# A change to a kernel

A Trainium2 kernel in raw Bass. Each change is traced through the code before it is run; then its result is given, and at the end why.

## The inputs

From the reference program:

~~~python
kernel_name = 'mk_xattn_ffn_d1_seqx_r4_99e47b'
~~~

The reference program's inputs, by name, type and shape:

~~~text
x: float32 [8, 512, 256]
ctx_512: float32 [8, 1024, 128]
L0_xattn_Wk: float32 [256, 256]
L0_xattn_bk: float32 [256]
L0_xattn_Wq: float32 [256, 256]
L0_xattn_bq: float32 [256]
L0_xattn_Wv: float32 [256, 256]
L0_xattn_bv: float32 [256]
L0_xattn_Wck: float32 [128, 256]
L0_xattn_bck: float32 [256]
L0_xattn_Wcq: float32 [256, 256]
L0_xattn_bcq: float32 [256]
L0_xattn_Wcv: float32 [128, 256]
L0_xattn_bcv: float32 [256]
L0_xattn_Wp: float32 [256, 256]
L0_xattn_bp: float32 [256]
L0_ffn_gate_w: float32 [8, 256]
L0_ffn_ln_gamma: float32 [256]
L0_ffn_ln_beta: float32 [256]
L0_ffn_fc1s: float32 [8, 1024, 256]
L0_ffn_b1s: float32 [8, 1024]
L0_ffn_fc2s: float32 [8, 256, 1024]
L0_ffn_b2s: float32 [8, 256]
~~~

## The kernel

This version passes the check below. Parts that the changes do not touch are left out, as marked.

~~~python
import itertools
from collections import namedtuple
from contextlib import ExitStack
import concourse.bass as bass
from concourse import mybir
F32 = mybir.dt.float32
F32R = mybir.dt.float32r
BF16 = mybir.dt.bfloat16
I32 = mybir.dt.int32
U32 = mybir.dt.uint32
ALU = mybir.AluOpType
ACT = mybir.ActivationFunctionType
AX = mybir.AxisListType
P = 128
H, D = 16, 16
UH = 4
UNITS = H // UH
# ... lines 18 to 21 left out
SIDES = 2
SIDE = P // SIDES
MAX_ROWS = SIDE - SHIFT_ROWS
SCALE = float(D) ** -0.5
EPS = 1e-5
NEG = -1e30
LOWEST = -3e38
CROSS_IT = 8
# ... lines 30 to 39 left out
V_PIECES = ("v", "vc0", "vc1")
OUT_PIECES = ("out_cross", "out_self")
PROJ_PIECES = ("proj0", "proj1")
LATER = ("yT0", "yT1", *PROJ_PIECES, "zT0", "zT1", "gate")
COL = {"q": (0, 512), "qc": (512, 1024), "k": (1024, 1536), "kc0": (1536, 2048), "kc1": (2048, 2560)}
BIAS = {"q": 0, "qc": 1, "k": 2, "kc0": 3, "kc1": 3}
Q_COLS, K_COLS = 1024, 1536
# ... lines 47 to 70 left out
def pieces(first, last):
    return [(g, i, name, half) for (g, i), names in sorted(PLAN.items()) for name, half in names
            if exists(name, half, g, first, last)]
HALF_ORDER = tuple(tuple(name for _, names in sorted(PLAN.items()) for name, half in names
                         if name in HALF_PIECES and half == hf) for hf in range(2))
def pieces_at(first, last, g, i):
    return [piece for piece in pieces(first, last) if piece[:2] == (g, i)]
PROLOGUE = (("y0T0", 0), ("y0T1", 0), *((n, 0) for n in HALF_PIECES), *((n, 1) for n in HALF_PIECES),
            *((n, 0) for n in V_PIECES), ("shift", 0))
ALONE = PROLOGUE.index(("v", 0))
UNWEIGHTED = 2
WARM_UP = 6
PIECE_EVERY = 5
def piece_beside(a):
    n = ALONE + a // PIECE_EVERY
# ... lines 86 to 91 stand in the diff
Piece = namedtuple("Piece", "name half of unit number copies")
def copies(names):
    return sum(is_copied(name) for name in names)
def prologue_piece(n):
    name, half = PROLOGUE[n]
    return Piece(name, half, 0, 0, n, copies([name for name, _ in PROLOGUE[:n + 1]]))
def earlier(b, first, count):
    n = count([name for name, _ in PROLOGUE])
    if not first:
        n = n + count([p[2] for p in pieces(True, False)]) + (b - 1) * count([p[2] for p in pieces(False, False)])
    return n
def batch_piece(b, first, last, g, i, name, half):
    done = pieces(first, last)
    names = [p[2] for p in done[:done.index((g, i, name, half)) + 1]]
    if name == "shift":
        unit = UNITS * b + g + 1
    else:
        unit = UNITS * b + g - 1
    of = b - 1 if name in LATER else b if name in V_PIECES and half == 1 else b + 1
    return Piece(name, half, of, unit, earlier(b, first, len) + len(names) - 1,
                 earlier(b, first, copies) + copies(names))
def find_piece(b, first, last, name, half=0):
    return batch_piece(b, first, last, *next(p for p in pieces(first, last) if p[2:] == (name, half)))
# ... lines 115 to 121 stand in the diff
    order = []
    for g in range(UNITS):
        for i in range(ITS):
            order += [("score", g, i, 0, 1), ("score", g, i, 0, 0)]
            order += [("piece", *p) for p in pieces_at(False, False, g, i) if not by_vector(p[2])]
# ... lines 127 to 169 left out
def attention(nc, x, ctx_in, w, z_rows, out, parts_dram, shift_dram, s_all, x1, z_sb, ident, z_out, base_out):
    B, T, C = x.shape
    CC, TC = ctx_in.shape[1:]
    KT = C // P
    NT = T // P
    NC_T = TC // P
    E = w["fc1s"].shape[0]
    assert T == 512 and C == 2 * P and CC == P and NC_T == CROSS_IT and NT == SELF_ITS + 1
    with ExitStack() as stack:
        def sb(name, shape, dt=F32):
            return stack.enter_context(nc.sbuf_tensor(name, shape, dt))
        def ps(name, shape):
            return stack.enter_context(nc.psum_tensor(name, shape, F32))
        def sem(name):
            return stack.enter_context(nc.semaphore(name))
# ... lines 185 to 197 left out
        bias_v = sb("bias_v", [P, 3, KT])
# ... lines 199 to 201 left out
        y_sb = sb("y_sb", [P, NT, C])
        y_add = sb("y_add", [P, NT, UH, D])
        rden = sb("rden", [P, 2, NT, UH])
        yT = sb("yT", [P, KT, T])
        zT = sb("zT", [P, KT, T])
        th = sb("th", [P, NT, E])
        stats = sb("stats", [P, 2, NT, 6])
        mean_var = sb("mean_var", [P, 2, NT, 2])
        rstd = sb("rstd", [P, 2, NT])
        minus_half = sb("minus_half", [P, NT])
# ... lines 212 to 218 left out
        shift = sb("shift", [2 * UH * NT, 2, P], F32R)
# ... lines 220 to 222 left out
        consts = sem("consts")
        x_in = sem("x_in"); c_in = sem("c_in"); xr_in = sem("xr_in")
        stats_done = [sem("stats0_done"), sem("stats1_done")]
        mv_done = [sem("mv0_done"), sem("mv1_done")]
# ... lines 227 to 233 stand in the diff
        slot_in = [sem(f"slot_in{s}") for s in range(UNITS)]
        first_in = [sem(f"first_in{p}") for p in range(UH // SIDES)]; second_in = sem("second_in")
        shift_high = sem("shift_high"); shift_low = sem("shift_low")
        maxin_ready = sem("maxin_ready")
# ... lines 238 to 240 left out
        shift_in = [sem(f"shift_in{s}") for s in range(UNITS)]
# ... lines 242 to 247 left out
        y_part = sem("y_part"); y_done = sem("y_done")
# ... lines 249 to 255 left out
        def number_of(piece):
            order = HALF_PIECES if piece.of == 0 else HALF_ORDER[piece.half]
            return 2 * len(HALF_PIECES) * piece.of + len(HALF_PIECES) * piece.half + order.index(piece.name)
        def freed(piece):
            if piece.name == "shift":
                return shift_low, piece.unit + 1
            if piece.name in COL and piece.of > 0:
                return whole_done, number_of(piece) - 2 * len(HALF_PIECES) + 1
            if piece.name in COL:
                return low_done, number_of(piece) + 1
            if piece.name in OUT_PIECES:
# ... lines 267 to 273 stand in the diff
            return low_done, number_of(piece) + 1
        def bank_of(turn):
            if turn[0] == "max" or turn[0] == "piece" and by_vector(turn[3]):
                return bank_ps[:, SCORE_BANKS + RING_TURNS.index(turn) % RING]
            return bank_ps[:, SCORE_TURNS.index(turn) % SCORE_BANKS]
        def buffer(u, i, pair):
            return (ITS * u + i) % PROB_BUFFERS * 2 + pair
        def parts_of(piece):
            if piece.of == 0 and piece.half == 1:
# ... lines 283 to 295 left out
        def tokens(dram, n):
            return dram[n].rearrange("(t p) c -> p t c", p=P)
        @block.sync
        def _(sp):
            def load_tokens(n):
                sp.dma_start(x_sb[:], tokens(x, n)).then_inc(x_in, 16)
# ... lines 302 to 310 left out
            def load_rest():
# ... lines 312 to 319 left out
                sp.dma_start(gateT[:], w["gate_w"].rearrange("p (t e) -> p t e", t=KT)).then_inc(rest_in, 16)
# ... lines 321 to 329 left out
            def fill(slot, halves, scores=None):
                if scores is not None:
                    sp.wait_ge(scores_ready, scores)
                hf, at = slot // 2, slot % 2 * UH * D
# ... lines 334 to 336 left out
                for r in range(len(Q_PART)):
                    for side in range(SIDES):
                        rows = slice(SIDE * side + D * r, SIDE * side + D * r + D)
# ... lines 340 to 343 left out
            def fill_directly(slot, pair, of_q, landed):
                a, e = (0, Q_COLS) if of_q else (Q_COLS, Q_COLS + K_COLS)
                stack = q_stack if of_q else k_stack
                for r, part in enumerate(Q_PART if of_q else K_PART):
                    for side in range(SIDES):
                        at = D * (UH * slot + SIDES * pair + side)
# ... lines 350 to 352 left out
            def put_shift(slot, number):
                sp.wait_ge(shift_low, number + 1)
                sp.dma_start(shift_dram[slot % 2].rearrange("t (r q) -> r t q", q=P), shift[:].bitcast(F32))\
                    .then_inc(shift_out, 16)
                sp.wait_ge(shift_out, 16 * number + 16)
                rows = shift_dram[slot % 2].rearrange("t (h s n) -> s t h n", s=SIDES, n=Q_COLS)
# ... lines 359 to 361 left out
            def store_results(n, done):
                sp.wait_ge(expert_scores, done)
                sp.dma_start(tokens(z_rows, n), z_sb[:]).then_inc(z_out, 16)
                sp.wait_ge(base_done, done)
                sp.dma_start(tokens(out, n), x1[:]).then_inc(base_out, 16)
            def stored(batches):
                sp.wait_ge(z_out, 16 * batches)
                sp.wait_ge(base_out, 16 * batches)
            def load_residual(n):
                sp.dma_start(x1[:], tokens(x, n)).then_inc(xr_in, 16)
            def batch(b, first, last, more):
# ... lines 373 to 379 left out
                if not last:
                    sp.wait_ge(*freed(find_piece(b, first, last, "vc1", 1)))
                    load_context(b + 1)
                put_shift(1, 4 * b + 1)
                if more:
                    sp.wait_ge(*freed(find_piece(b, first, last, "y0T1")))
# ... lines 386 to 408 left out
            sp.wait_ge(*freed(prologue_piece(PROLOGUE.index(("qc", 0)))))
            fill_directly(0, 0, True, first_in[0])
            sp.wait_ge(*freed(prologue_piece(PROLOGUE.index(("kc1", 0)))))
# ... lines 412 to 420 left out
            for side in range(SIDES):
                rows = k_stack[SIDE * side + MAX_ROWS:SIDE * side + SIDE].rearrange("p s h n -> p (s h n)").bitcast(F32)
                sp.dma_start(rows.rearrange("p (c n) -> p c n", n=T),
                             ones_row[0:SHIFT_ROWS].unsqueeze(1).broadcast_to(
                                 [SHIFT_ROWS, UNITS * UH // SIDES * K_COLS // T, T])).then_inc(ones_in, 16)
            put_shift(0, 0)
            sp.wait_ge(*freed(prologue_piece(PROLOGUE.index(("y0T1", 0)))))
            load_tokens(1)
            fill(2, 2)
            fill(3, 2)
            batch(0, True, False, True)
            for b in range(1, MORE):
# ... lines 433 to 439 stand in the diff
        def self_span(t, at):
            return Span(t, t * P, 0, t * P, at, at + T - t * P)
        def score_spans(i):
# ... lines 443 to 451 left out
        def _(pe):
# ... lines 453 to 465 left out
            def values(b, g, i):
                u = UNITS * b + g
                if i < CROSS_IT:
                    pe.wait_ge(exp_done, N_EXP * u + UH * i + UH)
# ... lines 470 to 474 left out
                tiles = CROSS_IT if i < CROSS_IT else NT
# ... lines 476 to 481 left out
            def max_input(b, g, a, bank):
# ... lines 483 to 486 left out
                elif b == 0 and g == 1:
                    if a == 0:
                        pe.wait_ge(second_in, DIRECT * UH // SIDES)
# ... lines 490 to 510 left out
            def piece(piece, bank):
# ... lines 512 to 522 left out
                elif name in ("yT0", "yT1"):
                    pe.wait_ge(y_done, UNITS * b + UNITS)
# ... lines 525 to 529 left out
                elif name in ("zT0", "zT1"):
                    pe.wait_ge(ln_done[1], b + 1)
# ... lines 532 to 536 left out
                elif name in ("y0T0", "y0T1"):
                    pe.wait_ge(ln_done[0], b + 1)
# ... lines 539 to 553 left out
                mm.then_inc(piece_full, 1)
            def bank_free(b, first, last, turn):
# ... lines 556 to 564 left out
                elif user[0] == "score":
                    _, g, i, p, side = user
                    pe.wait_ge(exp_done, N_EXP * (UNITS * b + g - back) + UH * i + 2 * p + 2 - side)
                else:
                    pe.wait_ge(*freed(batch_piece(b, first, last, *user[1:])))
            def batch(b, first, last):
                for g in range(UNITS):
                    for i in range(ITS):
                        def maxima(n):
                            turn = ("max", g, i, n)
                            if used(turn, first, last):
                                u, a = max_place(b, g, i, n)
                                bank_free(b, first, last, turn)
                                max_input(u // UNITS, u % UNITS, a, bank_of(turn)).then_inc(maxin_ready, 1)
# ... lines 579 to 585 left out
                        for at in pieces_at(first, last, g, i):
                            bank_free(b, first, last, ("piece", *at))
                            if at[2:] in (("q", 0), ("qc", 0), ("k", 0)):
                                pe.wait_ge(*freed(find_piece(b, first, last, "y0T1")))
                            elif at[2] == "proj0":
                                pe.wait_ge(*freed(find_piece(b, first, last, "yT1")))
                            elif at[2] == "gate":
                                pe.wait_ge(*freed(find_piece(b, first, last, "zT1")))
# ... lines 594 to 600 left out
            def prologue_maxima(start, stop):
                for s in range(start, stop):
# ... lines 603 to 607 left out
                    if n is not None:
                        if n >= ALONE + SCORE_BANKS:
                            pe.wait_ge(*freed(prologue_piece(n - SCORE_BANKS)))
# ... lines 611 to 617 left out
            for n in range(ALONE):
                if n == UNWEIGHTED:
                    pe.wait_ge(weights_in, LOADS)
                    pe.wait_ge(*freed(prologue_piece(n - 1)))
                if n >= BANKS:
                    pe.wait_ge(*freed(prologue_piece(n - BANKS)))
                piece(prologue_piece(n), prologue_bank(n))
            pe.wait_ge(rest_in, REST)
            pe.wait_ge(*freed(prologue_piece(ALONE - 1)))
            prologue_maxima(0, N_A)
            n = len(PROLOGUE) - 1
            pe.wait_ge(*freed(prologue_piece(n - 1)))
            piece(prologue_piece(n), prologue_bank(n))
            prologue_maxima(N_A, LEAD)
            pe.wait_ge(*freed(prologue_piece(n)))
            pe.wait_ge(ones_in, 16 * SIDES)
            batch(0, True, False)
            for b in range(1, B - 1):
                batch(b, False, False)
            batch(B - 1, False, True)
            for i in range(ITS - BEHIND, ITS):
                values(B - 1, UNITS - 1, i)
            pe.wait_ge(exp_done, N_EXP * UNITS * B)
            for n, (name, _) in enumerate(EPILOGUE):
                if n >= SCORE_BANKS:
                    pe.wait_ge(*freed(epilogue_piece(B - 1, n - SCORE_BANKS)))
                if name == "proj0":
                    pe.wait_ge(*freed(epilogue_piece(B - 1, EPILOGUE.index(("yT1", 0)))))
                elif name == "gate":
                    pe.wait_ge(*freed(epilogue_piece(B - 1, EPILOGUE.index(("zT1", 0)))))
                piece(epilogue_piece(B - 1, n), epilogue_bank(n))
                if name in MEANWHILE:
                    multiply_ones(MEANWHILE[name])
        @block.scalar
        def _(act):
            def exp_pair(b, g, i, p):
                u = UNITS * b + g
# ... lines 655 to 657 left out
                for side in (1, 0):
                    act.wait_ge(scores_ready, N_EXP * u + UH * i + 2 * p + 2 - side)
# ... lines 660 to 662 left out
            def copy_out(b, g, s):
                u = UNITS * b + g
                act.wait_ge(pv_done, ITS * u + (ITS if s else CROSS_IT))
                if s == 0 and u > 0:
                    act.wait_ge(y_part, 2 * u - 1)
                elif s == 1:
                    act.wait_ge(y_part, 2 * u)
                nc.scalar.copy(u_sb[:, s, :], out_ps[:]).then_inc(u_ready, 1)
# ... lines 671 to 677 stand in the diff
                    act.wait_ge(shift_out, 16 * unit)
                    nc.scalar.mul(shift[:, 0, :], bank[0:2 * UH * NT, 0:P], -1.0).then_inc(shift_high, 1)
                elif name in ("yT0", "yT1"):
                    nc.scalar.activation(yT[:, c, :], bank[:], ACT.Identity, bias=bias_v[:, 2, c:c + 1])\
                        .then_inc(copied, 1)
                elif name in ("zT0", "zT1", "y0T0", "y0T1"):
                    dst = (y0T if name[0] == "y" else zT)[:, c, :]
                    nc.scalar.copy(dst, bank[:]).then_inc(copied, 1)
                elif name == "gate":
                    nc.scalar.activation(th[:].rearrange("p t e -> p (t e)"), bank[:, 0:NT * E], ACT.Tanh)\
                        .then_inc(copied, 1)
# ... lines 689 to 698 left out
                else:
                    v = (v_self if name == "v" else v_cross)[:, hf, NT * c:NT * c + NT, :, 0:D]
                    nc.scalar.copy(v, bank[:].rearrange("p (t h d) -> p t h d", t=NT, d=D)).then_inc(copied, 1)
# ... lines 702 to 730 left out
        def _(dve):
            def maximum(b, g, a, bank):
# ... lines 733 to 737 left out
                dst = (chunk_max[:, h * NT + qt, chunk:chunk + 1] if kind == "cross"
                       else row_max[:, g % 2, h, 0, qt:qt + 1])
                dve.wait_ge(maxin_ready, N_A * u + a + 1)
                if kind == "cross":
                    nc.vector.tensor_reduce(dst, bank[:, 0:n], AX.X, ALU.max).then_inc(max_done, 1)
                else:
                    dve.sem_inc(diagonal_seen, 1)
                    nc.vector.tensor_tensor_reduce(masked[:, a % 2, 0:n], bank[:, 0:n], causal[:, T - n:T], 1.0, LOWEST,
                                                   ALU.add, ALU.max, dst).then_inc(max_done, 1)
            def finish_maxima(b, g):
                u = UNITS * b + g
                dve.wait_ge(max_done, N_A * u + N_A)
                nc.vector.tensor_reduce(row_max[:, g % 2, :, 1, :], chunk_max[:].rearrange("p (h t) c -> p h t c", h=UH),
# ... lines 751 to 760 stand in the diff
                for t in range(NT):
# ... lines 762 to 773 stand in the diff
                if name in OUT_PIECES:
                    s = OUT_PIECES.index(name)
                    g = unit % UNITS
                    sums = bank[:].rearrange("p (t h d) -> p t h d", t=NT, h=UH)
                    nc.vector.reciprocal(rden[:, s], sums[:, :, :, D]).then_inc(rden_done, 1)
                    if s:
                        dve.wait_ge(y_done, unit)
                        y = y_add[:]
# ... lines 782 to 784 left out
                    nc.vector.tensor_tensor(y, sums[:, :, :, 0:D], rden[:, s].unsqueeze(3).broadcast_to([P, NT, UH, D]),
                                            ALU.mult).then_inc(y_part, 1)
                else:
                    c = PROJ_PIECES.index(name)
                    dve.wait_ge(xb_done, b + 1)
                    rows = x1[:, 2 * c:2 * c + 2, :].rearrange("p t c -> p (t c)")
                    nc.vector.tensor_tensor(rows, bank[:], rows, ALU.add).then_inc(proj_added, 1)
            def low_half(piece, bank):
                name, hf = piece.name, piece.half
                dve.wait_ge(high_done, number_of(piece) + 1)
                nc.vector.scalar_tensor_tensor(
                    out=parts_of(piece)[:, 1], in0=bank[:], scalar=bias[:, BIAS[name], hf:hf + 1],
                    in1=parts_of(piece)[:, 0], op0=ALU.add, op1=ALU.subtract).then_inc(low_done, 1)
            def low_shift(piece, bank):
                dve.wait_ge(shift_high, piece.unit + 1)
# ... lines 800 to 805 stand in the diff
                nc.vector.tensor_scalar(s_all[:, :, bass.ds(b * NT, NT)], th[:].rearrange("p t e -> p e t"),
                                        1.0, 0.5, ALU.add, ALU.mult)
                nc.vector.tensor_scalar(z_sb[:, :, C:C + E], th[:], 1.0, 0.5, ALU.add, ALU.mult)\
                    .then_inc(expert_scores, 1)
            def piece(piece, bank):
                if by_vector(piece.name):
                    added(piece, bank)
                elif piece.name in COL and piece.of == 0:
                    low_half(piece, bank)
                elif piece.name == "shift":
# ... lines 816 to 821 stand in the diff
                        for n in range(A_AT[i]):
                            turn = ("max", g, i, n)
                            if n == ahead_of_pieces(i):
                                for at in pieces_at(first, last, g, i):
                                    piece(batch_piece(b, first, last, *at), bank_of(("piece", *at)))
                            if used(turn, first, last):
                                u, a = max_place(b, g, i, n)
                                maximum(u // UNITS, u % UNITS, a, bank_of(turn))
                                if a == N_A - 1:
                                    finish_maxima(u // UNITS, u % UNITS)
                        if (g, i) in TOKEN_STATS and more:
                            t = TOKEN_STATS[g, i]
                            dve.wait_ge(x_in, 16 * b + 48)
                            st = tile_stats(0, x_sb[:, t, :], t)
                            if t == NT - 1:
                                st.then_inc(stats_done[0], 1)
                                mean_and_var(0, b + 3)
                        if (g, i) in RESULT_STATS and not first:
                            t = RESULT_STATS[g, i]
                            dve.wait_ge(proj_added, 2 * b - 1 + t // 2)
                            st = tile_stats(1, x1[:, t, :], t)
                            if t == NT - 1:
                                st.then_inc(stats_done[1], 1)
# ... lines 845 to 859 left out
            nc.vector.tensor_tensor(bias_v[:, 2, :], bias_v[:, 0, :], bias_v[:, 1, :], ALU.add).then_inc(v_bias_done, 1)
# ... lines 861 to 869 left out
            for b in range(1, MORE):
                batch(b, False, False, True)
            batch(MORE, False, False, False)
# ... lines 873 to 900 stand in the diff
                pool.wait_ge(rstd_step[which], 2 * count)
                hold()
                for t in range(NT):
                    nz = nc.gpsimd.tensor_scalar(dst(t), src(t), mean_var[:, which, t, 0:1], rstd[:, which, t:t + 1],
                                                 ALU.subtract, ALU.mult)
                nz.then_inc(ln_done[which], 1)
            def residual(n):
                pool.wait_ge(xr_in, 16 * n + 16)
                for t in range(NT):
                    xb = nc.gpsimd.tensor_tensor(x1[:, t, :], x1[:, t, :], bias_p[:], ALU.add)
                xb.then_inc(xb_done, 1)
            def second_norm(n):
# ... lines 913 to 919 stand in the diff
                g = piece.unit % UNITS
                y = y_sb[:, :, g * UH * D:(g + 1) * UH * D]
                pool.wait_ge(*freed(piece))
                nc.gpsimd.tensor_tensor(y, y, y_add[:].rearrange("p t h d -> p t (h d)"), ALU.add).then_inc(y_done, 1)
            def split_halves(piece):
# ... lines 925 to 930 left out
                nc.gpsimd.tensor_tensor(parts[:, 1, a:e], parts[:, 1, a:e].bitcast(F32), parts[:, 0, a:e].bitcast(F32),
                                        ALU.subtract).then_inc(split_done, 1)
            def mask(b, g, i):
                u = UNITS * b + g
                for p in range(2):
                    pool.wait_ge(exp_done, N_EXP * u + UH * i + 2 * p + 2)
# ... lines 937 to 970 left out
            deviation(0, 1)
            pool.wait_ge(ln_done[0], 1)
            nc.gpsimd.memset(k_stack[:, 1:4].bitcast(F32), 0.0).then_inc(k_clear, 1)
            nc.gpsimd.memset(v_self[:], 1.0)
            nc.gpsimd.memset(v_cross[:], 1.0).then_inc(consts, 1)
            batch(0, True, False, True)
            for b in range(1, MORE):
# ... lines 978 to 987 stand in the diff
    BATCHES = z_rows.shape[0]
    K = NTOK // E
    TILES = NTOK // P
    KT, FT, NT = C // P, F // P, K // P
    assert C == 2 * P and K == 512
# ... lines 993 to 999 left out
    with ExitStack() as stack:
        def sb(name, shape, dt=F32):
            return stack.enter_context(nc.sbuf_tensor(name, shape, dt))
        def ps(name, shape):
            return stack.enter_context(nc.psum_tensor(name, shape, F32))
        def sem(name):
            return stack.enter_context(nc.semaphore(name))
# ... lines 1007 to 1010 left out
        rows = sb("rows", [P, NT, W_ROW])
        y = sb("y", [P, NT, C])
        yT = sb("ff_yT", [P, KT, K])
# ... lines 1014 to 1017 left out
        minus_half = sb("ff_minus_half", [P, NT])
# ... lines 1019 to 1021 left out
        iota = sb("iota", [P, P], BF16)
# ... lines 1023 to 1028 left out
        count = sb("count", [P, E])
        warm = sb("warm", [P, 512], BF16); minus_ones = sb("minus_ones", [P, P], BF16)
        chunk_from = sb("chunk_from", [P, NT + 1]); e_at = sb("e_at", [P, NT + 1, TILES]); e_sum = sb("e_sum", [P, TILES])
        above = sb("above", [P, E, TILES], BF16); tied = sb("tied", [P, E, TILES], BF16)
        chosen = sb("chosen", [P, E, TILES], BF16)
# ... lines 1034 to 1040 stand in the diff
        index_next = sb("index_next", [P, NT], I32); index = sb("index", [P, NT], I32)
        h_ps = ps("h_ps", [P, 2, K])
        o_ps = ps("o_ps", [P, 2, 512])
        transpose_ps = ps("transpose_ps", [P, 2, 512])
        count_ps = ps("count_ps", [P, E * TILES])
        list_ps = ps("list_ps", [P, 512])
        ahead_ps = o_ps[:, 0, 0:E * TILES]
        above_ps = o_ps[:, 1, 0:E * TILES]
# ... lines 1049 to 1058 left out
        list_step = sem("list_step"); onehot_ready = sem("onehot_ready"); onehot_used = sem("onehot_used")
        list_full = sem("list_full")
        rows_in = [sem(f"rows{t}_in") for t in range(NT)]; stats_done = sem("ff_stats_done"); mv_done = sem("ff_mv_done")
        rstd_step = sem("ff_rstd_step"); y_done = sem("ff_y_done")
# ... lines 1063 to 1068 left out
        def _(sp):
# ... lines 1070 to 1073 left out
            def load_b2(e):
                sp.dma_start(b2[:], w["b2s"][bass.ds(e, 1), :].broadcast_to([P, C])).then_inc(b2_in, 16)
            def expert(e, last):
                if not last:
                    sp.wait_ge(h_full, FT * e + FT)
                    load_w1(e + 1)
                    sp.wait_ge(o_biased, NT * e + NT)
# ... lines 1081 to 1086 stand in the diff
            sp.dma_start(b1T[:], w["b1s"]).then_inc(small_in, 16)
            for name, tile in (("ln_gamma", gamma), ("ln_beta", beta)):
                sp.dma_start(tile[:], w[name].rearrange("(t p) -> p t", p=P),
                             allow_slow_non_contiguous=True).then_inc(small_in, 16)
# ... lines 1091 to 1093 left out
        def _(pe):
            def item_y(e, k):
                n = KT * e + k
                if e > 0:
                    pe.wait_ge(item_free, n - 1)
                pe.wait_ge(y_done, e + 1)
                for t in range(NT):
                    mm = pe.transpose(transpose_ps[:, k, t * P:(t + 1) * P], y[:, t, k * P:(k + 1) * P], ident[:])
# ... lines 1102 to 1108 stand in the diff
            def expert(e, last):
                for f in range(FT):
                    if f == 0:
                        pe.wait_ge(w1_in, 16 * e + 16)
                    if f >= 2:
                        pe.wait_ge(h_done, FT * e + f - 1)
                    for k in range(KT):
                        if f == 0:
                            pe.wait_ge(item_free, KT * e + k + 1)
# ... lines 1118 to 1150 left out
            pe.transpose(low_ps, bottom_wide[:], ident[:]).then_inc(low_full, 1)
# ... lines 1152 to 1185 left out
        def _(dve):
            def item_y(e, k):
                dve.wait_ge(item_full, KT * e + k + 1)
                nc.vector.tensor_scalar(yT[:, k, :], transpose_ps[:, k], gamma[:, k:k + 1], beta[:, k:k + 1],
                                        ALU.mult, ALU.add).then_inc(item_free, 1)
            def list_head(e):
# ... lines 1192 to 1194 left out
                at = place[:, e, :]
# ... lines 1196 to 1201 left out
                nc.vector.tensor_tensor(e_col[:], e_at[:, 0:NT, :], e_at[:, 1:NT + 1, :], ALU.subtract).then_inc(list_step, 1)
                dve.wait_ge(list_step, s + 2)
                nc.vector.scalar_tensor_tensor(out=e_row[:], in0=e_sum[:], scalar=-float(P), in1=at,
                                               op0=ALU.mult, op1=ALU.add).then_inc(list_step, 1)
                dve.wait_ge(list_step, s + 3)
                for v in range(2):
                    st = nc.vector.tensor_tensor(e_rhs[:, :, v, :], e_col[:].rearrange("p c t -> p t c"),
                                                 token[:, v, :].unsqueeze(2).broadcast_to([P, TILES, NT]), ALU.mult)
                st.then_inc(list_step, 1)
                dve.wait_ge(list_step, s + LIST_STEPS)
# ... lines 1212 to 1220 stand in the diff
                dve.wait_ge(list_full, 2 * e + 1)
                if e > 0:
                    dve.wait_ge(expert_set, e)
                nc.vector.scalar_tensor_tensor(out=index_next[:], in0=e_list[:, 0:NT], scalar=float(P),
                                               in1=e_list[:, NT:2 * NT], op0=ALU.mult, op1=ALU.add)\
                    .then_inc(list_full, 1)
            def norm_stats(e):
                for n, tiles in enumerate(norm_parts(e)):
                    for t in tiles:
                        dve.wait_ge(rows_in[t], 16 * e + 16)
                        st = nc.vector.bn_stats(stats[:, t, :], rows[:, t, 0:C])
                    st.then_inc(stats_done, 1)
                    dve.wait_ge(stats_done, norms(e, n))
                    nc.vector.memset(dve_idle[:], 0.0)
# ... lines 1235 to 1247 stand in the diff
                for t in range(NT):
                    dve.wait_ge(rows_in[t], 16 * e + 16)
                nc.vector.tensor_copy(index[:], index_next[:])
                nc.vector.tensor_copy(weight[:], rows[:, :, C + e])\
                    .then_inc(expert_set, 1)
            def expert(e, last):
# ... lines 1254 to 1260 left out
                for t in range(NT):
# ... lines 1262 to 1264 left out
                    nc.vector.tensor_tensor(o[:, t, :], o_ps[:, t % 2, 0:C], b2[:], ALU.add).then_inc(o_biased, 1)
                    dve.wait_ge(o_biased, NT * e + t + 1)
                    nc.vector.tensor_scalar(o[:, t, :], o[:, t, :], weight[:, t:t + 1], None, ALU.mult)\
                        .then_inc(o_done, 1)
# ... lines 1269 to 1275 stand in the diff
            def choose(part, base, products):
                flat = lambda tile: tile[:, part, :].rearrange("p e t -> p (e t)")
                wide = lambda tile: tile[:, part].unsqueeze(2).broadcast_to([P, part.stop - part.start, TILES])
                cols = slice(TILES * part.start, TILES * part.stop)
                def ranks(step, n):
                    dve.wait_ge(route_ps, products + n)
                    nc.vector.tensor_tensor_scan(flat(scan), flat(not_first), count_ps[:, cols], 0.0, ALU.mult, ALU.add)\
# ... lines 1283 to 1285 left out
                    nc.vector.tensor_tensor(flat(place), flat(scan), ahead_ps[:, cols], ALU.add).then_inc(route, 1)
# ... lines 1287 to 1289 left out
                nc.vector.tensor_tensor(tied[:, part, :], s_part, wide(low), ALU.is_equal).then_inc(route, 1)
                dve.wait_ge(route_ps, products + 1)
                nc.vector.tensor_reduce(count[:, part], above_ps[:, cols].rearrange("p (e t) -> p e t", t=TILES), AX.X,
                                        ALU.add).then_inc(route, 1)
                dve.wait_ge(route, base + 3)
                nc.vector.tensor_scalar(room[:, part], count[:, part], -1.0, float(K), ALU.mult, ALU.add).then_inc(route, 1)
# ... lines 1296 to 1298 left out
                nc.vector.tensor_tensor(tmp[:, part, :], tmp[:, part, :], tied[:, part, :], ALU.mult).then_inc(route, 1)
                dve.wait_ge(route, base + 8)
                nc.vector.tensor_tensor(chosen[:, part, :], tmp[:, part, :], above[:, part, :], ALU.add).then_inc(route, 1)
# ... lines 1302 to 1315 left out
            for r in range(ROUNDS):
# ... lines 1317 to 1321 left out
                if r > 0:
                    nc.vector.scalar_tensor_tensor(out=bottom[:], in0=passes[:], scalar=step[r - 1], in1=bottom[:],
                                                   op0=ALU.mult, op1=ALU.add).then_inc(bottom_set, 1)
# ... lines 1325 to 1332 left out
                if r < ROUNDS - 1:
                    dve.wait_ge(ahead_set, r + 1)
                    nc.vector.scalar_tensor_tensor(out=levels[:], in0=passes[:].broadcast_to([P, TESTS]), scalar=step[r],
                                                   in1=levels_ahead[:], op0=ALU.mult, op1=ALU.add).then_inc(levels_set, 1)
# ... lines 1337 to 1344 left out
            choose(FIRST, 0, 0)
            list_head(0)
            onehots(0)
# ... lines 1348 to 1355 stand in the diff
            for e in range(E):
                expert(e, e == E - 1)
        @block.gpsimd
        def _(pool):
            idle = itertools.cycle(range(1, 17))
            def hold():
                c = next(idle)
                nc.gpsimd.tensor_tensor(pool_idle[:, c:c + 1], pool_idle[:, 0:1], pool_idle[:, 0:1], ALU.add)
# ... lines 1364 to 1373 left out
            def reciprocal_deviation(e):
                for n, tiles in enumerate(norm_parts(e)):
                    at = slice(tiles.start, tiles.stop)
                    pool.wait_ge(mv_done, norms(e, n))
                    hold()
                    nc.gpsimd.tensor_scalar(rstd[:, at], mean_var[:, at, 1], EPS, None, ALU.add).then_inc(rstd_step, 1)
                    pool.wait_ge(rstd_step, 2 * norms(e, n) - 1)
                    nc.gpsimd.tensor_tensor(rstd[:, at], rstd[:, at], minus_half[:, at], ALU.pow).then_inc(rstd_step, 1)
            def scatter(e):
                for t in range(NT):
                    pool.wait_ge(o_done, NT * e + t + 1)
                    hold()
                    pool.indirect_dma_start(
                        out=out_flat, out_offset=bass.IndirectOffsetOnAxis(ap=index[:, t:t + 1].bitcast(U32), axis=0),
                        in_=o[:, t, :], in_offset=None, compute_op=ALU.add).then_inc(added, 16)
# ... lines 1389 to 1414 left out
            pool.wait_ge(z_out, 16 * BATCHES)
            gather(0)
            reciprocal_deviation(0)
            pool.wait_ge(base_out, 16 * BATCHES)
# ... lines 1419 to 1423 left out
            pool.wait_ge(added, 16 * NT * E)
CHOSEN_STEP = 9
RANK_STEPS, RANK_PRODUCTS = 12, 5
# ... lines 1427 to 1432 stand in the diff
    return (range(tiles - 1), range(tiles - 1, tiles)) if e == 0 else (range(tiles),)
def norms(e, n):
    return sum(len(norm_parts(k)) for k in range(e)) + n + 1
# ... lines 1436 to 1459 left out
def program(nc, x, ctx_in, w, out, z_rows=None):
    B, T, C = x.shape
    E = w["fc1s"].shape[0]
    if z_rows is None:
        z_rows = nc.dram_tensor("z_rows", (B, T, C + E), F32).ap()
    parts_dram = nc.dram_tensor("parts_dram", (2, 2, P, Q_COLS + K_COLS), F32).ap()
    shift_dram = nc.dram_tensor("shift_dram", (2, SHIFT_ROWS, UH * Q_COLS), F32).ap()
    with ExitStack() as stack:
        s_all = stack.enter_context(nc.sbuf_tensor("s_all", [P, E, B * T // P], F32))
        x1 = stack.enter_context(nc.sbuf_tensor("x1", [P, T // P, C], F32))
        z_sb = stack.enter_context(nc.sbuf_tensor("z_sb", [P, T // P, C + E], F32))
        ident = stack.enter_context(nc.sbuf_tensor("ident", [P, P], F32))
# ... lines 1472 to 1475 stand in the diff
~~~

## The check

Each version is built for the chip and then run in the instruction-level simulator with its race detector on. The run must end, and the outputs must be finite and agree with the reference within bounds. A version can fail by a data race, a semaphore race, a deadlock, NaN or inf, wrong values, a read of memory that it has not written, or a refusal by the build. The simulator fills memory that was never written with NaN and refuses most reads of bytes that still belong to an earlier tile.

## Change 1, to the kernel above

~~~diff
--- before.py
+++ after.py
@@ -86,6 +86,7 @@
     return n if a >= 0 and a % PIECE_EVERY == 0 and n < len(PROLOGUE) - 1 else None
 EPILOGUE = (("out_cross", 0), ("out_self", 0), ("yT0", 0), ("yT1", 0), ("proj0", 0), ("proj1", 0), ("zT0", 0),
             ("zT1", 0), ("gate", 0))
+LAST_BY_VECTOR = ("yT1", "zT1")
 MEANWHILE = {"out_self": 1, "yT1": 1, "proj1": 4, "zT1": 1}
 def is_copied(name):
     return not (name in COL or name == "shift" or name in OUT_PIECES or name in PROJ_PIECES)
@@ -115,7 +116,8 @@
 def epilogue_piece(b, n):
     names = [*(p[2] for p in pieces(False, True)), *(name for name, _ in EPILOGUE[:n + 1])]
     return Piece(*EPILOGUE[n], b, UNITS * b + UNITS - 1, earlier(b, False, len) + len(names) - 1,
-                 earlier(b, False, copies) + copies(names))
+                 earlier(b, False, copies) + copies(names[:len(pieces(False, True))]) +
+                 copies([name for name in names[len(pieces(False, True)):] if name not in LAST_BY_VECTOR]))
 def by_vector(name):
     return name in OUT_PIECES or name in PROJ_PIECES
 def score_turns():
@@ -227,7 +229,7 @@
         rstd_step = [sem("rstd0_step"), sem("rstd1_step")]
         ln_done = [sem("ln0_done"), sem("ln1_done")]
         piece_full = sem("piece_full")
-        copied = sem("copied"); proj_added = sem("proj_added")
+        copied = sem("copied"); last_copied = sem("last_copied"); proj_added = sem("proj_added")
         high_done = sem("high_done"); low_done = sem("low_done")
         whole_done = sem("whole_done"); rounded = sem("rounded"); split_done = sem("split_done")
         parts_out = sem("parts_out")
@@ -267,7 +269,11 @@
                 return y_part, 2 * piece.unit + OUT_PIECES.index(piece.name) + 1
             if piece.name in PROJ_PIECES:
                 return proj_added, 2 * piece.of + PROJ_PIECES.index(piece.name) + 1
+            if last_by_vector(piece):
+                return last_copied, LAST_BY_VECTOR.index(piece.name) + 1
             return copied, piece.copies
+        def last_by_vector(piece):
+            return piece.of == B - 1 and piece.name in LAST_BY_VECTOR
         def halves_ready(piece):
             if piece.of > 0:
                 return split_done, number_of(piece) - 2 * len(HALF_PIECES) + 1
@@ -433,7 +439,6 @@
                 batch(b, False, False, True)
             batch(MORE, False, False, False)
             batch(B - 1, False, True, False)
-            store_results(B - 1, B)
         Span = namedtuple("Span", "tile keys queries q0 at end")
         def cross_span(t):
             return Span(t, T + t * P, T, 0, 0, T)
@@ -671,7 +676,7 @@
             def piece(piece, bank):
                 name, hf, unit = piece.name, piece.half, piece.unit
                 c = int(name[-1]) if name[-1].isdigit() else 0
-                if by_vector(name):
+                if by_vector(name) or last_by_vector(piece):
                     return
                 act.wait_ge(piece_full, piece.number + 1)
                 if name == "shift":
@@ -751,10 +756,10 @@
                                         AX.X, ALU.max).then_inc(rowmax_done, 1)
             def tile_stats(which, row, t):
                 return nc.vector.bn_stats(stats[:, which, t, :], row)
-            def mean_and_var(which, count):
+            def mean_and_var(which, count, tiles=range(NT)):
                 dve.wait_ge(stats_done[which], count)
                 nc.vector.memset(dve_idle[:], 0.0)
-                for t in range(NT):
+                for t in tiles:
                     ag = nc.vector.bn_aggr(mean_var[:, which, t, :], stats[:, which, t, :])
                 ag.then_inc(mv_done[which], 1)
             def norm_stats(which, rows, count):
@@ -762,12 +767,13 @@
                     st = tile_stats(which, rows(t), t)
                 st.then_inc(stats_done[which], 1)
                 mean_and_var(which, count)
-            def normalize(which, dst, src, count):
+            def normalize(which, dst, src, count, tiles=range(NT)):
                 dve.wait_ge(rstd_step[which], 2 * count)
-                for t in range(NT):
+                for t in tiles:
                     nz = nc.vector.tensor_scalar(dst(t), src(t), mean_var[:, which, t, 0:1], rstd[:, which, t:t + 1],
                                                  ALU.subtract, ALU.mult)
-                nz.then_inc(ln_done[which], 1)
+                if tiles[-1] == NT - 1:
+                    nz.then_inc(ln_done[which], 1)
             def added(piece, bank):
                 name, b, unit = piece.name, piece.of, piece.unit
                 dve.wait_ge(piece_full, piece.number + 1)
@@ -800,6 +806,16 @@
                 nc.vector.scalar_tensor_tensor(
                     out=shift[:, 1, :], in0=bank[0:2 * UH * NT, 0:P], scalar=-1.0, in1=shift[:, 0, :],
                     op0=ALU.mult, op1=ALU.subtract).then_inc(shift_low, 1)
+            def last_copy(piece, bank):
+                dve.wait_ge(piece_full, piece.number + 1)
+                if piece.name == "yT1":
+                    nc.vector.tensor_scalar(yT[:, 1, :], bank[:], bias_v[:, 2, 1:2], None, ALU.add).then_inc(last_copied, 1)
+                else:
+                    nc.vector.tensor_copy(zT[:, 1, :], bank[:]).then_inc(last_copied, 1)
+            def last_heads(piece):
+                y = y_sb[:, :, (UNITS - 1) * UH * D:]
+                dve.wait_ge(*freed(piece))
+                nc.vector.tensor_tensor(y, y, y_add[:].rearrange("p t h d -> p t (h d)"), ALU.add).then_inc(y_done, 1)
             def expert_weights(piece):
                 b = piece.of
                 dve.wait_ge(*freed(piece))
@@ -816,6 +832,8 @@
                     low_shift(piece, bank)
                 elif piece.name == "gate":
                     expert_weights(piece)
+                elif last_by_vector(piece):
+                    last_copy(piece, bank)
             def batch(b, first, last, more):
                 for g in range(UNITS):
                     for i in range(ITS):
@@ -873,28 +891,32 @@
             batch(B - 1, False, True, False)
             for n, (name, _) in enumerate(EPILOGUE):
                 piece(epilogue_piece(B - 1, n), epilogue_bank(n))
+                if name == "out_self":
+                    last_heads(epilogue_piece(B - 1, n))
                 if name in PROJ_PIECES:
                     c = PROJ_PIECES.index(name)
+                    tiles = range(2 * c, 2 * c + 2)
                     dve.wait_ge(proj_added, 2 * B - 1 + c)
-                    tile_stats(1, x1[:, 2 * c, :], 2 * c)
-                    st = tile_stats(1, x1[:, 2 * c + 1, :], 2 * c + 1)
+                    for t in tiles:
+                        st = tile_stats(1, x1[:, t, :], t)
+                    st.then_inc(stats_done[1], 1)
+                    mean_and_var(1, B + c, tiles)
                 if name == "proj1":
-                    st.then_inc(stats_done[1], 1)
-                    mean_and_var(1, B)
-                    normalize(1, lambda t: z_sb[:, t, 0:C], lambda t: x1[:, t, :], B)
+                    for c in range(2):
+                        normalize(1, lambda t: z_sb[:, t, 0:C], lambda t: x1[:, t, :], B + c, range(2 * c, 2 * c + 2))
         @block.gpsimd
         def _(pool):
             idle = itertools.cycle(range(1, 17))
             def hold():
                 c = next(idle)
                 nc.gpsimd.tensor_tensor(pool_idle[:, c:c + 1], pool_idle[:, 0:1], pool_idle[:, 0:1], ALU.add)
-            def deviation(which, count):
+            def deviation(which, count, at=slice(0, NT)):
                 pool.wait_ge(mv_done[which], count)
                 hold()
-                nc.gpsimd.tensor_scalar(rstd[:, which], mean_var[:, which, :, 1], EPS, None, ALU.add)\
+                nc.gpsimd.tensor_scalar(rstd[:, which, at], mean_var[:, which, at, 1], EPS, None, ALU.add)\
                     .then_inc(rstd_step[which], 1)
                 pool.wait_ge(rstd_step[which], 2 * count - 1)
-                nc.gpsimd.tensor_tensor(rstd[:, which], rstd[:, which], minus_half[:], ALU.pow)\
+                nc.gpsimd.tensor_tensor(rstd[:, which, at], rstd[:, which, at], minus_half[:, at], ALU.pow)\
                     .then_inc(rstd_step[which], 1)
             def normalize(which, dst, src, count):
                 deviation(which, count)
@@ -913,7 +935,8 @@
                 if n < B - 1:
                     normalize(1, lambda t: z_sb[:, t, 0:C], lambda t: x1[:, t, :], n + 1)
                 else:
-                    deviation(1, n + 1)
+                    for c in range(2):
+                        deviation(1, n + 1 + c, slice(2 * c, 2 * c + 2))
                 pool.wait_ge(ln_done[1], n + 1)
                 nc.gpsimd.tensor_tensor(x1[:], x1[:], z_sb[:, :, 0:C], ALU.add).then_inc(base_done, 1)
             def add_heads(piece):
@@ -978,10 +1001,9 @@
                 batch(b, False, False, True)
             batch(MORE, False, False, False)
             batch(B - 1, False, True, False)
-            add_heads(epilogue_piece(B - 1, EPILOGUE.index(("out_self", 0))))
             residual(B - 1)
             second_norm(B - 1)
-def feed_forward(nc, w, z_rows, out, s_all, ident, z_out, base_out):
+def feed_forward(nc, w, z_rows, out, s_all, ident, x1, z_sb, z_out, base_out):
     E, C, F = w["fc1s"].shape
     NTOK = z_rows.shape[0] * z_rows.shape[1]
     W_ROW = z_rows.shape[2]
@@ -1034,7 +1056,7 @@
         not_first = sb("not_first", [P, E, TILES]); scan = sb("scan", [P, E, TILES])
         place = sb("place", [P, E, TILES]); tmp = sb("tmp", [P, E, TILES])
         room = sb("room", [P, E])
-        e_col = sb("e_col", [P, 4, TILES]); e_row = sb("e_row", [P, TILES])
+        e_col = sb("e_col", [P, 4, TILES]); e_row = sb("e_row", [P, TILES], BF16)
         onehot = sb("onehot", [P, TILES, P], BF16)
         e_rhs = sb("e_rhs", [P, TILES, 2, NT], BF16)
         e_list = sb("e_list", [P, 2 * NT])
@@ -1081,6 +1103,9 @@
                     load_b2(e + 1)
                     sp.wait_ge(o_full, NT * e + NT)
                     load_w2(e + 1)
+            tokens = lambda dram: dram[BATCHES - 1].rearrange("(t p) c -> p t c", p=P)
+            sp.dma_start(tokens(z_rows), z_sb[:]).then_inc(z_out, 16)
+            sp.dma_start(tokens(out), x1[:]).then_inc(base_out, 16)
             load_w1(0)
             load_w2(0)
             load_b2(0)
@@ -1102,7 +1127,8 @@
                 mm.then_inc(item_full, 1)
             def list_products(e):
                 for t in range(TILES):
-                    pe.wait_ge(onehot_ready, TILES * e + t + 1)
+                    if t % TOGETHER == 0:
+                        pe.wait_ge(onehot_ready, (TILES * e + t) // TOGETHER + 1)
                     mm = pe.matmul(list_ps[:, 0:2 * NT], onehot[:, t], e_rhs[:, t].rearrange("p v c -> p (v c)"),
                                    start=t == 0, stop=t == TILES - 1)
                     mm.then_inc(onehot_used, 1)
@@ -1212,9 +1238,10 @@
             def onehots(e):
                 if e > 0:
                     dve.wait_ge(onehot_used, TILES * e)
-                for t in range(TILES):
-                    nc.vector.tensor_scalar(onehot[:, t], iota[:], e_row[:, t:t + 1], None, ALU.is_equal)\
-                        .then_inc(onehot_ready, 1)
+                for t in range(0, TILES, TOGETHER):
+                    nc.vector.tensor_tensor(onehot[:, t:t + TOGETHER], iota[:].unsqueeze(1).broadcast_to([P, TOGETHER, P]),
+                                            e_row[:, t:t + TOGETHER].unsqueeze(2).broadcast_to([P, TOGETHER, P]),
+                                            ALU.is_equal).then_inc(onehot_ready, 1)
             def list_tail(e):
                 dve.wait_ge(onehot_used, TILES * e + TILES)
                 nc.vector.tensor_copy(e_list[:], list_ps[:, 0:2 * NT]).then_inc(list_full, 1)
@@ -1235,13 +1262,14 @@
                     for t in tiles:
                         ag = nc.vector.bn_aggr(mean_var[:, t, :], stats[:, t, :])
                     ag.then_inc(mv_done, 1)
-            def normalize(e):
-                for n, tiles in enumerate(norm_parts(e)):
-                    dve.wait_ge(rstd_step, 2 * norms(e, n))
-                    for t in tiles:
-                        nz = nc.vector.tensor_scalar(y[:, t, :], rows[:, t, 0:C], mean_var[:, t, 0:1], rstd[:, t:t + 1],
-                                                     ALU.subtract, ALU.mult)
-                nz.then_inc(y_done, 1)
+            def normalize(e, n):
+                tiles = norm_parts(e)[n]
+                dve.wait_ge(rstd_step, 2 * norms(e, n))
+                for t in tiles:
+                    nz = nc.vector.tensor_scalar(y[:, t, :], rows[:, t, 0:C], mean_var[:, t, 0:1], rstd[:, t:t + 1],
+                                                 ALU.subtract, ALU.mult)
+                if tiles[-1] == NT - 1:
+                    nz.then_inc(y_done, 1)
             def take_over(e):
                 if e > 0:
                     dve.wait_ge(added, 16 * NT * e)
@@ -1269,7 +1297,7 @@
                     if not last and t == STATS_AT:
                         norm_stats(e + 1)
                     if not last and t == NORM_AT:
-                        normalize(e + 1)
+                        normalize(e + 1, 0)
                     if not last and t == NT - 2:
                         for k in range(KT):
                             item_y(e + 1, k)
@@ -1348,8 +1376,9 @@
             list_tail(0)
             choose(OTHERS, RANK_STEPS, RANK_PRODUCTS)
             norm_stats(0)
+            normalize(0, 0)
             list_head(1)
-            normalize(0)
+            normalize(0, 1)
             dve.wait_ge(small_in, 48)
             for k in range(KT):
                 item_y(0, k)
@@ -1427,6 +1456,7 @@
 ONES_PER_ROUND, ROUNDS_WITH_ONES = 4, 5
 ONES_BEFORE_RANKS, ONES_BETWEEN_RANKS, ONES_BEFORE_ITEMS = 2, 2, 16
 LIST_AFTER = 4
+TOGETHER = 4
 STATS_AT, NORM_AT = 0, 1
 LIST_STEPS = 5
 def norm_parts(e, tiles=4):
@@ -1472,4 +1502,4 @@
         z_out = stack.enter_context(nc.semaphore("z_out"))
         base_out = stack.enter_context(nc.semaphore("base_out"))
         attention(nc, x, ctx_in, w, z_rows, out, parts_dram, shift_dram, s_all, x1, z_sb, ident, z_out, base_out)
-        feed_forward(nc, w, z_rows, out, s_all, ident, z_out, base_out)
+        feed_forward(nc, w, z_rows, out, s_all, ident, x1, z_sb, z_out, base_out)
~~~

### Trace

1. Hunks in order.
- `LAST_BY_VECTOR = ("yT1", "zT1")`; `epilogue_piece` leaves those names out of the epilogue's `copies`.
- New semaphore `last_copied`; `freed` returns it for those pieces when `piece.of == B - 1`.
- Sync drops `store_results(B - 1, B)`.
- Scalar skips those two pieces.
- `mean_and_var`, `normalize` and `deviation` take tile ranges (`stats`, `mean_var`, `rstd`, sems `[1]`).
- Vector gains `last_copy` (writes `yT[:, 1]`, `zT[:, 1]`) and `last_heads` (`y_sb`, `y_done`); the epilogue splits statistics in two.
- GpSimd drops the last `add_heads` and runs `deviation` twice.
- `feed_forward` takes `x1`, `z_sb` and stores them.
- `e_row` becomes BF16; `onehots` works four tiles at once; `onehot_ready` is recounted.
- `normalize(e, n)` runs one part; for expert 0 `list_head(1)` sits between the parts.

2. Copy counts. Epilogue order is out_cross, out_self, yT0, yT1, proj0, proj1, zT0, zT1, gate. Let c be `copied` when the last batch's pieces end. Scalar increments for yT0 (c+1), zT0 (c+2), gate (c+3). The formula gives the same, because yT1 and zT1 are filtered from the epilogue part only and the batch's own pieces are counted in full. Those carry earlier `of` values, so Scalar still copies them. Vector's `expert_weights` waits c+3, which is reached. The counts agree.

3. Who writes the operands of proj0? Before the change both halves of `yT` came from Scalar: `nc.scalar.activation(yT[:, c, :], bank[:], ...)` with `.then_inc(copied, 1)`. PE's wait before proj0 is `pe.wait_ge(*freed(epilogue_piece(B - 1, EPILOGUE.index(("yT1", 0)))))`. It formerly meant `copied >= c+2`, and since ScalarE is a strict FIFO, yT0's copy was covered as well. Now the same line gives `last_copied >= 1`, which Vector alone increments, in `last_copy`.

4. Does anything carry yT0's Scalar copy to Vector's increment? `last_copy` waits only `piece_full >= piece.number + 1`, a PE increment. PE issues the yT1 transposes after the yT0 transposes, without needing yT0's copy for data. Vector's earlier instructions in the epilogue are out_cross, out_self and `last_heads`; none waits on `copied` for yT0. The Trainium skill's architecture overview says the engines run in parallel and synchronize only through semaphores, so Vector's finish says nothing of Scalar's. The proj result covers two token tiles of C = 256 columns in one bank (`x1[:, 2 * c:2 * c + 2, :]`), and its contraction over C needs `yT[:, 0]` and `yT[:, 1]`.

5. Could the bank wait close it? PE also does `if n >= SCORE_BANKS: pe.wait_ge(*freed(epilogue_piece(B - 1, n - SCORE_BANKS)))`. For proj0, n = 4.
- SCORE_BANKS = 2: it waits for piece 2, yT0, and closes the gap; at gate, n = 8 waits for piece 6, zT0.
- SCORE_BANKS = 3: piece 1, out_self, through `y_part`.
- SCORE_BANKS = 4: piece 0, out_cross, through `y_part`.
- SCORE_BANKS = 5: no wait at proj0.
Only 1 or 2 closes it. The constant is in a left-out line. `bank_ps` holds SCORE_BANKS + RING banks, and `out_ps` takes part of the 8. Scores come four per step (`UH * i + 2 * p + 2 - side`) and share these banks with the copied pieces, which makes more than two likely. The body of the proj matmul is left out too; its explicit wait stands outside in the printed loop, which suggests none inside.

6. The same question for gate. PE waits `freed` of zT1, now `last_copied >= 2`. zT0 is copied by Scalar (`nc.scalar.copy(dst, bank[:])`). With SCORE_BANKS = 4 the bank wait at n = 8 is on proj0; with 3, on proj1; with 5, on yT1. None is on `copied`. So `zT[:, 0]` has the same gap: PE's read is not ordered after Scalar's write.

7. Split norm. Before the epilogue `stats_done[1]` is B-1. proj0 raises it to B, `mean_and_var(1, B, 0..1)` raises `mv_done[1]` to B; proj1 makes both B+1. GpSimd raises `rstd_step[1]` to 2B, then 2B+2; Vector waits 2B and 2B+2. `ln_done[1]` rises once, on tiles[-1] = 3, to B, as PE and GpSimd wait. Overwriting `mean_var` tiles 0 and 1 early is covered: proj waits `xb_done >= b + 1`, and `residual(B-1)` follows `second_norm(B-2)` on GpSimd. These counts hold.

8. `last_heads`. Out_self first waits `y_done >= unit` = 4B-1, so all GpSimd increments precede Vector's own, which makes 4B. `last_heads` waits `y_part` for its own writes. The slice starts at 3·64 = 192 and takes 64 columns, matching `y_add`. No mixed-increment race appears.

9. Moved stores. Sync no longer waits for `expert_scores` and `base_done` of the last batch; the DMAs open the next stage's sync program. That needs the end of attention's block to join the engines; the block lines are left out. `load_w1(0)` into storage reused after attention's stack needs the same join. GpSimd still waits `z_out` and `base_out` at 16·BATCHES, and the DMAs wait for nothing behind it, so no cycle.

10. `e_row` in BF16. Matches lie among integers within 128, exact in BF16; larger integers cannot round down into that range. The broadcast operands are [P, 4, 128], all SBUF, all on partition 0. TILES = 4·BATCHES divides by 4, so an expert adds TILES/4 increments; PE waits 1 at t = 0, 2 at t = 4, and TILES/4 at t = TILES-4. `list_head` ends by waiting for its own steps, so `e_row` is written first.

11. `normalize(0, 0)` waits `rstd_step >= 2`, `normalize(0, 1)` waits 4; `norm_stats(0)` has already issued both parts, so GpSimd can supply both. Expert 1 waits 2·3 = 6. `y_done` rises once per expert. No hang.

12. Weighing. The counts, the norm split and the one-hot grouping hold on paper. The fault is that one wait used to cover two Scalar copies, and now covers only Vector's: proj0 reads `yT[:, 0]` and gate reads `zT[:, 0]` with no edge from Scalar, unless SCORE_BANKS is at most 2. Scalar starts earlier, so values may well be right, but the race detector should report the unordered read, with proj0 met first. The forecast is a data race in the epilogue, with the unseen constant as the main doubt.

Verdict before the run: it fails with a data race (chance of passing: 24 in 100).

### Result

The version failed with a data race.

~~~text
RaceCondition: Single-core race (core 0)
READ(yT) without proper synchronization with prior op WRITE(yT) which is Activation instruction #1684, but this READ is only synchronized with Activation instructions through #1683.
Prior Instruction I-14784 : ACT Activation wait:S[piece_full]>=290 out=[dt.float32@yT_set:[[1024, 128], [1, 512]]] in=[dt.float32@bank_ps_set+1024:[[3584, 128], [1, 512]], dt.float32@bias_v_set+4:[[6, 128], [1, 1]], 1, 0] func=ActivationFunctionType.Identity  update:S[copied]++1
Current Instruction I-10517 :  PE Matmult wait:S[last_copied]>=1 out=[dt.float32@bank_ps_set+512:[[3584, 128], [1, 256]]] in=[dt.float32@w_p_set:[[512, 128], [1, 256]], dt.float32@yT_set:[[1024, 128], [1, 128]]] start_tensor_calc=True stop_tensor_calc=False tile_size=(128, 128) tile_position=(0, 0) 
  Fil
~~~

## Trying a fix

Steps 3 and 4 found it: Activation instruction #1684, behind `piece_full` >= 290, writes `yT[:, 0]`; the PE Matmult waits only `last_copied` >= 1 and is synchronized with Activation through #1683. Step 6 names the same slip for `zT[:, 0]` at gate. Both consumers need Scalar's `copied` count too.

~~~diff
--- before.py
+++ after.py
@@ -648,6 +648,8 @@
                     pe.wait_ge(*freed(epilogue_piece(B - 1, n - SCORE_BANKS)))
                 if name == "proj0":
+                    pe.wait_ge(*freed(epilogue_piece(B - 1, EPILOGUE.index(("yT0", 0)))))
                     pe.wait_ge(*freed(epilogue_piece(B - 1, EPILOGUE.index(("yT1", 0)))))
                 elif name == "gate":
+                    pe.wait_ge(*freed(epilogue_piece(B - 1, EPILOGUE.index(("zT0", 0)))))
                     pe.wait_ge(*freed(epilogue_piece(B - 1, EPILOGUE.index(("zT1", 0)))))
                 piece(epilogue_piece(B - 1, n), epilogue_bank(n))
~~~

The waits are for `copied` >= c+1 before proj0 and c+2 before gate, the counts of yT0 and zT0, so both halves of each operand are ordered before PE reads them. Scalar needs only the transposes PE has already issued, so no cycle arises, and the next `copied` increment follows the counted one on Scalar. The moved stores and the BF16 `e_row` remain the main places where a hidden second fault could show. Chance of passing: 84 in 100.

The patched version passed the check.

The run confirms that both gaps are closed in the simulator, though no run tested the gate wait alone, and the patched version was not run on a chip. The patch cures the fault: PE now awaits Scalar's writes of `yT[:, 0]` and `zT[:, 0]` as well as Vector's of the other halves. It keeps the change whole and adds only order that the two reads need.

## Why change 1 failed

Two engines are ordered only through semaphores; the rule is from the Trainium skill's architecture overview, and the race report bears it out. Before the change both halves came from Scalar's one in-order queue, so the later half's `copied` count covered the earlier half as well. A chip can be harmed: the matmul may read `yT` before Scalar has written it; how often is not run.

The trace in hindsight. The trace's forecast was right, by the right cause. Steps 3 and 4 decided it; step 5 showed which bank counts would have closed the gap. It rested on the unseen `SCORE_BANKS`; the offsets in the message make 3 likely, as `epilogue_bank` is not printed. Step 6's second fault follows from the printed waits if `SCORE_BANKS` is 3 and the left-out gate body does not itself wait for `copied`; it was not reported, since the run stopped at proj0. Step 2's reason is too wide: the batch's own yT1 and zT1 pieces carry an earlier `of`, but by `batch_piece` a V piece of half 1 carries `of` equal to `b`; Scalar copies it because its name is not in `LAST_BY_VECTOR`, so the counts still agree. Its pass supports steps 7, 8, 10 and 11, and step 9's join on left-out block lines, in the simulator only.

To carry over. When one of several producers behind a single wait moves to another engine, list every buffer half the consumer reads and check that each writer's write is still ordered before the read, by a wait for its own semaphore or by a chain of waits that includes it; a later piece's count covers earlier ones when one in-order engine makes them all, or when the later piece's writer has itself waited for them.
